# Clearing of the aggregate tables split between the preparation and the edge phase, with a shorter early phase of the scatter-adds

A Trainium2 kernel in raw Bass, reviewed for correctness before it was run.

## The reference

~~~python
import numpy as np
import jax
import jax.numpy as jnp
def _softmax(x, axis=-1):
    return jax.nn.softmax(x, axis=axis)
def _gelu(x):
    return jax.nn.gelu(x, approximate=True)
def _silu(x):
    return jax.nn.silu(x)
def _sigmoid(x):
    return jax.nn.sigmoid(x)
def _layernorm(x, axis=-1, eps=1e-05):
    m = jnp.mean(x, axis=axis, keepdims=True)
    v = jnp.var(x, axis=axis, keepdims=True)
    return (x - m) / jnp.sqrt(v + eps)
def _scatter_add(tgt, idx, src, axis=0):
    return tgt.at[idx].add(src)
def _segment_sum(src, seg, n):
    return jax.ops.segment_sum(src, seg, n)
kernel_name = 'mk_gnn_ffn_d1_gnn_r8_fdf1f8'
def setup_inputs(seed: int=0):
    np.random.seed(seed)
    _w = jnp.asarray
    def _rec_inputs():
        import jax
        import jax.numpy as jnp
        _gk = jax.random.key(seed)
        x = -0.0002117 + 1 * jax.random.normal(jax.random.fold_in(_gk, 1), (12500, 256), jnp.float32)
        _s = jax.random.randint(jax.random.fold_in(_gk, 2), (100000,), 0, 12500, jnp.int32)
        _d = jax.random.randint(jax.random.fold_in(_gk, 3), (100000,), 0, 12500, jnp.int32)
        _loop = jnp.arange(12500, dtype=jnp.int32)
        src = jnp.concatenate([_s, _d, _loop])
        dst = jnp.concatenate([_d, _s, _loop])
        _o = jnp.argsort(dst, stable=True)
        src = src[_o]
        dst = dst[_o]
        edge_weight = jax.random.uniform(jax.random.fold_in(_gk, 12), (212500,), jnp.float32, 0.0, 1)
        return (x, src, dst, edge_weight)
    x, src, dst, edge_weight = _rec_inputs()
    def _L0_gnn_setup():
        import jax, jax.numpy as jnp
        import numpy as np
        N_NODES = 12500
        N_EDGES = 400000
        IN_C = 256
        OUT_C = 256
        key = jax.random.key(seed)
        k1, k2, k3, k4, k5 = jax.random.split(key, 5)
        limit = float(np.sqrt(6.0 / (IN_C + OUT_C)))
        W = jax.random.uniform(k2, (IN_C, OUT_C), jnp.float32, -limit, limit)
        return {'x': jax.random.normal(k1, (N_NODES, IN_C), jnp.float32), 'W': W, 'bias': jnp.zeros((OUT_C,), jnp.float32), 'edge_row': jax.random.randint(k3, (N_EDGES,), 0, N_NODES, jnp.int32), 'edge_col': jax.random.randint(k4, (N_EDGES,), 0, N_NODES, jnp.int32), 'edge_val': jax.random.uniform(k5, (N_EDGES,), jnp.float32)}
    _L0_gnn_all = _L0_gnn_setup()
    _L0_gnn_in = {k: v for k, v in _L0_gnn_all.items() if k in ('W', 'bias')}
    del _L0_gnn_all
    def _L0_ffn_setup():
        import jax, jax.numpy as jnp
        import numpy as np
        B, S, D = (8, 512, 256)
        H = 4 * D
        CAPACITY = 0.5
        key = jax.random.key(seed)
        ks = jax.random.split(key, 6)
        x = jax.random.normal(ks[0], (B, S, D), dtype=jnp.float32)
        attention_mask = jnp.zeros((B, 1, 1, S), dtype=jnp.float32)
        wr = jax.random.normal(ks[1], (D, 1), dtype=jnp.float32) * 0.02
        br = jnp.zeros((1,), dtype=jnp.float32)
        w1 = jax.random.normal(ks[2], (D, H), dtype=jnp.float32) * 0.02
        b1 = jnp.zeros((H,), dtype=jnp.float32)
        w2 = jax.random.normal(ks[3], (H, D), dtype=jnp.float32) * 0.02
        b2 = jnp.zeros((D,), dtype=jnp.float32)
        return {'x': x, 'attention_mask': attention_mask, 'wr': wr, 'br': br, 'w1': w1, 'b1': b1, 'w2': w2, 'b2': b2}
    _L0_ffn_all = _L0_ffn_setup()
    _L0_ffn_in = {k: v for k, v in _L0_ffn_all.items() if k in ('attention_mask', 'wr', 'br', 'w1', 'b1', 'w2', 'b2')}
    del _L0_ffn_all
    return {'x': x, 'src': src, 'dst': dst, 'edge_weight': edge_weight, 'L0_gnn_W': _L0_gnn_in['W'], 'L0_gnn_bias': _L0_gnn_in['bias'], 'L0_ffn_attention_mask': _L0_ffn_in['attention_mask'], 'L0_ffn_wr': _L0_ffn_in['wr'], 'L0_ffn_br': _L0_ffn_in['br'], 'L0_ffn_w1': _L0_ffn_in['w1'], 'L0_ffn_b1': _L0_ffn_in['b1'], 'L0_ffn_w2': _L0_ffn_in['w2'], 'L0_ffn_b2': _L0_ffn_in['b2']}
def reference(x, src, dst, edge_weight, L0_gnn_W, L0_gnn_bias, L0_ffn_attention_mask, L0_ffn_wr, L0_ffn_br, L0_ffn_w1, L0_ffn_b1, L0_ffn_w2, L0_ffn_b2):
    import jax
    import jax.numpy as jnp
    def _L0_gnn_ref(x, W, bias, edge_row, edge_col, edge_val):
        import jax, jax.numpy as jnp
        import numpy as np
        N_NODES = 12500
        N_EDGES = 400000
        IN_C = 256
        OUT_C = 256
        h = x @ W
        msgs = h[edge_col] * edge_val[:, None]
        agg = jax.ops.segment_sum(msgs, edge_row, num_segments=N_NODES)
        return agg + bias
    def _L0_ffn_ref(x, attention_mask, wr, br, w1, b1, w2, b2):
        import jax, jax.numpy as jnp
        import numpy as np
        B, S, D = (8, 512, 256)
        H = 4 * D
        CAPACITY = 0.5
        b, s, d = x.shape
        weights = (jnp.einsum('bsd,do->bso', x, wr) + br)[..., 0]
        k = max(1, int(CAPACITY * s))
        kk = k - 1 if k > 1 else 1
        _, idx = jax.lax.top_k(weights, k)
        sel_idx = idx[:, :kk]
        sel = jnp.take_along_axis(x, sel_idx[:, :, None], axis=1)
        h = jax.nn.gelu(jnp.einsum('bkd,dh->bkh', sel, w1) + b1)
        y = jnp.einsum('bkh,hd->bkd', h, w2) + b2
        w_sel = jnp.take_along_axis(weights, sel_idx, axis=1)
        y = y * w_sel[..., None]
        batch_idx = jnp.arange(b)[:, None]
        processed = jnp.zeros_like(x).at[batch_idx, sel_idx].set(y)
        return processed + x
    x = x + _L0_gnn_ref(_layernorm(x, axis=-1), L0_gnn_W, L0_gnn_bias, src, dst, edge_weight)
    x = x + _L0_ffn_ref(_layernorm(x, axis=-1)[None], L0_ffn_attention_mask, L0_ffn_wr, L0_ffn_br, L0_ffn_w1, L0_ffn_b1, L0_ffn_w2, L0_ffn_b2)[0]
    return x
_drawn_inputs = setup_inputs
def setup_inputs(seed=0):
    import zlib
    import numpy as np
    out = dict(_drawn_inputs(seed))
    spreads = {'L0_gnn_bias': (0.0, 0.1), 'L0_ffn_b1': (0.0, 0.8), 'L0_ffn_b2': (0.0, 0.8)}
    factors = {'L0_ffn_wr': 6.09, 'L0_ffn_w1': 6.145, 'L0_ffn_w2': 5.744}
    for name, (base, spread) in spreads.items():
        noise = np.random.default_rng([zlib.crc32(name.encode()), seed]).standard_normal(out[name].shape)
        drawn = base * np.exp(spread * noise) if base else spread * noise
        out[name] = jnp.asarray(drawn.astype(out[name].dtype))
    for name, factor in factors.items():
        out[name] = (out[name] * factor).astype(out[name].dtype)
    return out
~~~

## The kernel before

This version passed the check below.

Parts that the change does not touch are left out, as marked.

~~~python
from contextlib import ExitStack
import concourse.bass as bass
from concourse import mybir
P = 128
F32 = mybir.dt.float32
F32R = mybir.dt.float32r
BF16 = mybir.dt.bfloat16
I32 = mybir.dt.int32
ALU = mybir.AluOpType
ACT = mybir.ActivationFunctionType
AX = mybir.AxisListType
EPS = 1e-5
TABLES = 4
EARLY = 2
CLEAR_ROWS = 11
EDGES_PER_SUPER = 1024
CH = EDGES_PER_SUPER // P
SUPERS = 2
BATCH = 4
TG = 4
WEIGHTS = 8
NFIELD = 5
SRC, REL, WGT, SPARE, DST = range(NFIELD)
PAIRS = ((0, 0), (0, 1), (1, 0))
def is_zero(value):
    return isinstance(value, int) and value == 0
class Steps:
    def __init__(self, engine, sem):
        self.engine, self.sem, self.base, self.k = engine, sem, 0, 0
    def rebase(self, base):
        self.base, self.k = base, 0
    def wait(self, instruction):
        instruction.then_inc(self.sem, 1)
        self.k += 1
        self.engine.wait_ge(self.sem, self.base + self.k)
def wait_if(engine, sem, value):
    if not isinstance(value, int) or value > 0:
        engine.wait_ge(sem, value)
def build_constants(nc, k, sem):
    g = nc.gpsimd
    st = Steps(g, sem)
    st.wait(g.memset(k["ident"][:], 0.0))
    st.wait(g.affine_select(out=k["ident"][:], in_=k["ident"][:], compare_op=ALU.not_equal, fill=1.0,
                            base=0, pattern=[[-1, P]], channel_multiplier=1))
    st.wait(g.memset(k["lower"][:], 1.0))
    st.wait(g.affine_select(out=k["lower"][:], in_=k["lower"][:], compare_op=ALU.is_gt, fill=0.0,
                            base=0, pattern=[[-1, P]], channel_multiplier=1))
    st.wait(g.memset(k["before"][:], 1.0))
    st.wait(g.affine_select(out=k["before"][:], in_=k["before"][:], compare_op=ALU.is_gt, fill=0.0,
# ... lines 50 to 55 left out
    st.wait(g.memset(k["eps"][:], EPS))
    st.wait(g.memset(k["zero"][:], 0.0))
    return st.k
def build(nc, x, src, dst, wgt, W, bias, wr, br, w1, b1, w2, b2, out):
    N, D = x.shape
    E = src.shape[0]
    H = w1.shape[1]
    KD, KH = D // P, H // P
    NT = -(-N // P)
    LAST = N - (NT - 1) * P
    GROUPS = NT // TG
    TAIL = NT - GROUPS * TG
    S = -(-E // EDGES_PER_SUPER)
    S += S % SUPERS
    Q = S // SUPERS
    OVER = S * EDGES_PER_SUPER - E
    BATCHES = SUPERS * CH // BATCH
    NCH = SUPERS * CH
    KEPT = max(1, int(0.5 * N)) - 1
    SLOTS = -(-KEPT // P)
    SG = SLOTS // TG
    STAIL = SLOTS - SG * TG
    assert Q <= P and OVER < EDGES_PER_SUPER and GROUPS % 2 == 0 and TAIL and SG % 2 == 0 and STAIL == 1
    CLEARS = -(-(N + P) // (P * CLEAR_ROWS))
    ROWS = CLEARS * P * CLEAR_ROWS
    assert ROWS >= N + P and ROWS >= NT * P
    xn_dram = nc.dram_tensor("xn_rows", [NT * P, D], F32, kind="Internal").ap()
    tables = [nc.dram_tensor(f"aggregate{i}", [ROWS, D], F32, kind="Internal").ap() for i in range(TABLES)]
    def tile_rows(a, g, tiles=TG):
        return a[bass.ds(g * (TG * P), tiles * P), :].rearrange("(t p) d -> p t d", p=P)
    with ExitStack() as whole:
        def sb(ctx, name, shape, dt=F32):
            return ctx.enter_context(nc.sbuf_tensor(name, shape, dt))
        def sem(name):
            return whole.enter_context(nc.semaphore(name))
        consts = {
            "ident": sb(whole, "ident", [P, P]),
            "lower": sb(whole, "lower", [P, P]),
# ... lines 94 to 98 left out
        }
        ident, lower, before, ones = (consts[n] for n in ("ident", "lower", "before", "ones"))
        row, col = consts["row"], consts["col"]
        w1_parts = sb(whole, "w1_parts", [P, 2, KD, H], F32R)
        w2_parts = sb(whole, "w2_parts", [P, 2, KH, D], F32R)
        b1_sb = sb(whole, "b1_sb", [P, KH])
        b2_sb = sb(whole, "b2_sb", [P, D])
        wr_sb = sb(whole, "wr_sb", [P, D])
        br_sb = sb(whole, "br_sb", [P, 1])
        bias_sb = sb(whole, "bias_sb", [P, D])
        W_sb = sb(whole, "W_sb", [P, KD, D])
        consts_ready = sem("consts_ready")
        weights_loaded = sem("weights_loaded")
        table_cleared = [sem(f"table_cleared{i}") for i in range(TABLES)]
        table_added = [sem(f"table_added{i}") for i in range(TABLES)]
        CONSTS = 11
        held = sem("held")
        def hold(engine):
            engine.sem_inc(held, 1)
        eps = consts["eps"]
        with ExitStack() as edge_ctx:
            consts["zero"] = sb(edge_ctx, "zero", [P, CLEAR_ROWS * D])
            edges = sb(edge_ctx, "edges", [P, Q + 1, SUPERS, NFIELD, CH])
            window_row = sb(edge_ctx, "window_row", [1, Q + 1, SUPERS], I32)
            flag = sb(edge_ctx, "flag", [1, 1], I32)
            prepare(nc, locals())
            edge_sums(nc, locals())
        with ExitStack() as late:
            kept_row = sb(late, "kept_row", [P, (SG + 2) * TG], I32)
            base_stored = sem("base_stored")
            with ExitStack() as middle:
                base = sb(middle, "base", [P, NT, D])
                wts = sb(middle, "wts", [P, NT])
                combine(nc, locals())
                choose(nc, locals())
            ffn(nc, locals())
def prepare(nc, v):
    (src, dst, wgt, consts, edges, window_row, flag, tables, table_cleared, sem, sb) = (
        v[n] for n in "src dst wgt consts edges window_row flag tables table_cleared sem sb".split())
    N, D, Q, OVER, KD = (v[n] for n in "N D Q OVER KD".split())
    ident, zero, col = consts["ident"], consts["zero"], consts["col"]
    consts_ready, weights_loaded = v["consts_ready"], v["weights_loaded"]
    E1 = EDGES_PER_SUPER
    with ExitStack() as c:
        src_i = sb(c, "src_i", [Q, SUPERS, E1], I32)
        dst_i = sb(c, "dst_i", [Q, SUPERS, E1], I32)
        lists = [sb(c, n, [Q, SUPERS, E1]) for n in ("src_f", "rel_f", "wgt_f", "dst_f")]
        src_f, rel_f, wgt_f, dst_f = lists
        fields = (SRC, REL, WGT, DST)
        lo = sb(c, "lo", [Q, SUPERS])
        hi = sb(c, "hi", [Q, SUPERS])
        spread = sb(c, "spread", [Q, SUPERS])
        first = sb(c, "first", [Q, SUPERS])
        wide = sb(c, "wide", [Q, SUPERS])
        wide_row = sb(c, "wide_row", [1, SUPERS, Q])
        any_wide = sb(c, "any_wide", [1, 1])
        spare = sb(c, "spare", [P, 1])
        w1_sb = sb(c, "w1_sb", [P, KD, v["H"]])
        w2_sb = sb(c, "w2_sb", [P, v["KH"], D])
        BANKS = 4
        turn_ps = [c.enter_context(nc.psum_tensor(f"turn_ps{i}", [P, 4, P], F32)) for i in range(BANKS)]
        src_loaded = sem("src_loaded")
        dst_loaded = sem("dst_loaded")
        wgt_loaded = sem("wgt_loaded")
        lists_ready = sem("lists_ready")
        rel_ready = sem("rel_ready")
        turned = sem("turned")
        turn_copied = sem("turn_copied")
        meta_turned = sem("meta_turned")
        meta_read = sem("meta_read")
        split_step = sem("split_step")
        dve_step = sem("prepare_dve_step")
        NTURN = len(lists) * SUPERS * (CH // 4)
        LIST_DMAS = 4
        block = c.enter_context(nc.Block())
        @block.gpsimd
        def _(pool):
            n = build_constants(nc, consts, consts_ready)
            assert n == v["CONSTS"]
            pool.wait_ge(weights_loaded, 16 * WEIGHTS)
            for n, (w, parts) in enumerate(((w1_sb, v["w1_parts"]), (w2_sb, v["w2_parts"]))):
                nc.gpsimd.tensor_copy(parts[:, 0, :, :], w[:]).then_inc(split_step, 1)
                pool.wait_ge(split_step, n + 1)
                nc.gpsimd.tensor_tensor(parts[:, 1, :, :], w[:], parts[:, 0, :, :].bitcast(F32), ALU.subtract)
        @block.sync
        def _(sp):
            for a, t, loaded in ((dst, dst_i, dst_loaded), (src, src_i, src_loaded), (wgt, wgt_f, wgt_loaded)):
                sp.dma_start(t[0:1, 0, :], a[0:E1].rearrange("(o e) -> o e", o=1)).then_inc(loaded, 16)
                sp.dma_start(t[0:1, 1, :], a[E1 - OVER:2 * E1 - OVER].rearrange("(o e) -> o e", o=1)).then_inc(loaded, 16)
                for q0, q1 in ((1, 8), (8, Q)):
                    sp.dma_start(t[q0:q1, :, :], a[q0 * SUPERS * E1 - OVER:q1 * SUPERS * E1 - OVER]
                                 .rearrange("(q g e) -> q g e", g=SUPERS, e=E1)).then_inc(loaded, 16)
            sp.wait_ge(consts_ready, v["CONSTS"])
            for t in range(TABLES):
                for z in range(v["CLEARS"]):
                    rows = P * CLEAR_ROWS
                    sp.dma_start(tables[t][z * rows:(z + 1) * rows, :].rearrange("(p r) d -> p (r d)", r=CLEAR_ROWS),
                                 zero[:]).then_inc(table_cleared[t], 16)
        @block.scalar
        def _(act):
            for a, t in ((v["w1"].rearrange("(k p) n -> p k n", p=P), w1_sb),
                         (v["w2"].rearrange("(k p) n -> p k n", p=P), w2_sb),
                         (v["W"].rearrange("(k p) n -> p k n", p=P), v["W_sb"]),
                         (v["b2"].partition_broadcast(P), v["b2_sb"]),
                         (v["wr"].rearrange("n o -> (n o)").partition_broadcast(P), v["wr_sb"]),
                         (v["br"].partition_broadcast(P), v["br_sb"]),
                         (v["bias"].partition_broadcast(P), v["bias_sb"])):
                act.dma_start(t[:], a).then_inc(weights_loaded, 16)
            with nc.allow_non_contiguous_dma(reason="the bias of the first product, once"):
                act.dma_start(v["b1_sb"][:], v["b1"].rearrange("(c p) -> p c", p=P)).then_inc(weights_loaded, 16)
            for n in range(NTURN):
                f, g, half = n // (SUPERS * 2), n // 2 % SUPERS, n % 2
                act.wait_ge(turned, n + 1)
                act.activation(edges[:, 0:Q, g, fields[f], 4 * half:4 * half + 4],
                               turn_ps[n % BANKS][:, :, 0:Q].rearrange("p k q -> p q k"), ACT.Copy).then_inc(turn_copied, 1)
        @block.vector
        def _(dve):
            st = Steps(dve, dve_step)
            vec = nc.vector
            vec.memset(edges[:, Q, :, :, :], 0.0)
            vec.memset(window_row[0:1, Q:Q + 1, :], 0)
            dve.wait_ge(dst_loaded, 16 * LIST_DMAS)
            st.wait(vec.tensor_copy(dst_f[:], dst_i[:]))
            vec.tensor_reduce(lo[:], dst_f[:], op=ALU.min, axis=AX.X)
            st.wait(vec.tensor_reduce(hi[:], dst_f[:], op=ALU.max, axis=AX.X))
            st.wait(vec.tensor_scalar(first[:], lo[:], float(N - P), None, ALU.min))
            st.wait(vec.tensor_tensor(spread[:], hi[:], first[:], ALU.subtract))
            vec.tensor_scalar(wide[:], spread[:], float(P), None, ALU.is_ge).then_inc(lists_ready, 1)
            for g in range(SUPERS):
                last = vec.tensor_scalar(rel_f[:, g, :], dst_f[:, g, :], first[:, g:g + 1], None, ALU.subtract)
            last.then_inc(rel_ready, 1)
            dve.wait_ge(src_loaded, 16 * LIST_DMAS)
            vec.tensor_copy(src_f[:], src_i[:]).then_inc(rel_ready, 1)
# ... lines 232 to 245 left out
        def _(pe):
# ... lines 247 to 249 left out
            for g in range(SUPERS):
                t.transpose(turn_ps[0][0:1, g, 0:Q], first[:, g:g + 1], ident[0:Q, 0:Q])
                last = t.transpose(turn_ps[1][0:1, g, 0:Q], wide[:, g:g + 1], ident[0:Q, 0:Q])
            last.then_inc(meta_turned, 1)
# ... lines 254 to 262 left out
def edge_sums(nc, v):
    hold = v['hold']
    (x, consts, edges, window_row, flag, tables, table_cleared, table_added, sem, sb) = (
        v[n] for n in "x consts edges window_row flag tables table_cleared table_added sem sb".split())
    N, D, Q, NCH, BATCHES, ROWS = (v[n] for n in "N D Q NCH BATCHES ROWS".split())
    ident, lower, row = consts["ident"], consts["lower"], consts["row"]
    PER_SUPER = CH // BATCH
    with ExitStack() as c:
        def ps(name, shape):
            return c.enter_context(nc.psum_tensor(name, shape, F32))
        cur = sb(c, "cur", [P, SUPERS, NFIELD, CH])
        same = sb(c, "same", [P, 2, BATCH, P])
        earlier = sb(c, "earlier", [P, BATCH, P])
        dups = sb(c, "dups", [P, BATCH])
        moved = sb(c, "moved", [P, BATCH])
        pick = sb(c, "pick", [P, 2, BATCH, P])
        mix_sb = sb(c, "mix_sb", [P, 2, BATCH, P])
        raw = sb(c, "raw", [P, SUPERS, D])
        window = sb(c, "window", [P, SUPERS, D])
        stats = sb(c, "stats", [P, BATCH, 6])
        mv = sb(c, "mv", [P, BATCH, 2])
        std = sb(c, "std", [P, BATCH])
        gathered = sb(c, "gathered", [P, SUPERS, CH, D])
        target = sb(c, "target", [P, SUPERS, CH], I32)
        put_row = sb(c, "put_row", [P, NCH], I32)
        msg = sb(c, "msg", [P, 2 * BATCH, D])
        src_ps = [ps(f"src_ps{i}", [P, BATCH, P]) for i in range(2)]
        mix_ps = [ps(f"mix_ps{i}", [P, BATCH, P]) for i in range(2)]
        msg_ps = [ps(f"msg_ps{i}", [P, 2, D]) for i in range(4)]
        cur_ready = sem("cur_ready")
        src_turned = sem("src_turned")
        picked = sem("picked")
        rows_ready = sem("rows_ready")
        mix_done = sem("mix_done")
        mix_copied = sem("mix_copied")
        msg_done = sem("msg_done")
        msg_copied = sem("msg_copied")
        window_loaded = [sem(f"window_loaded{i}") for i in range(SUPERS)]
        target_ready = sem("target_ready")
        window_ready = sem("window_ready")
        mv_ready = sem("mv_ready")
        std_ready = sem("std_ready")
        rows_gathered = [sem(f"rows_gathered{i}") for i in range(SUPERS)]
        edge_step = sem("edge_dve_step")
        block = c.enter_context(nc.Block())
        def steps(engine, body):
            for q in range(EARLY + 1):
                body(q)
            with engine.Fori(EARLY + 1, Q) as q:
                body(q)
        def place(t, j):
            if isinstance(t, int) and t < EARLY * BATCHES:
                return j % (TABLES // 2), 2 * t + j // (TABLES // 2)
            return j, t + (EARLY * BATCHES if j < TABLES // 2 else -EARLY * BATCHES)
        def wait_added(engine, t, j):
            table, adds = place(t, j)
            engine.wait_ge(table_added[table], 16 * (adds + 1))
        def vector_body(dve, general):
            vec = nc.vector
            st = Steps(dve, edge_step)
            def window_stats(q, g):
                dve.wait_ge(window_loaded[g], 16 * (q + 1))
                return vec.bn_stats(stats[:, 0, :], raw[:, g, :])
            def window_norm(q, g):
                wait_if(dve, msg_done, 2 * PER_SUPER * (SUPERS * q + g - 1))
                vec.tensor_scalar(window[:, g, :], raw[:, g, :], mv[:, 0, 0:1], std[:, 0:1],
                                  ALU.subtract, ALU.mult).then_inc(window_ready, 1)
            def norm_gathered(q, g, hb):
                t = PER_SUPER * (SUPERS * q + g) + hb
                if hb == 0:
                    dve.wait_ge(rows_gathered[g], 16 * CH * (q + 1))
                rows = gathered[:, g, hb * BATCH:(hb + 1) * BATCH, :]
                for k in range(BATCH):
                    last = vec.bn_stats(stats[:, k, :], rows[:, k, :])
                st.wait(last)
                hold(dve)
                for k in range(BATCH):
                    last = vec.bn_aggr(mv[:, k, :], stats[:, k, :])
                last.then_inc(mv_ready, 1)
                dve.wait_ge(std_ready, t + 1)
                st.wait(vec.reciprocal(std[:], std[:]))
                for k in range(BATCH):
                    last = vec.tensor_scalar(rows[:, k, :], rows[:, k, :], mv[:, k, 0:1], std[:, k:k + 1],
                                             ALU.subtract, ALU.mult)
                last.then_inc(window_ready, 1)
            def body(q):
                for g in range(SUPERS):
                    dve.wait_ge(cur_ready, SUPERS * q + g + 1)
# ... lines 351 to 400 left out
            if not general:
                st.wait(window_stats(0, 0))
                vec.bn_aggr(mv[:, 0, :], stats[:, 0, :]).then_inc(mv_ready, 1)
            first = st.k
            for q in range(EARLY + 1):
                body(q)
                assert st.k == first + (q + 1) * a_step
            with dve.Fori(EARLY + 1, Q) as q:
                st.rebase(first + q * a_step)
                body(q)
        @block.vector
        def _(dve):
# ... lines 413 to 417 left out
        def tensor_body(pe, general):
# ... lines 419 to 434 left out
            def message(t, q, bt):
# ... lines 436 to 442 left out
                for half in range(2):
# ... lines 444 to 450 left out
                    last.then_inc(msg_done, 1)
            def body(q):
                first = is_zero(q)
                for bt in range(BATCHES):
                    t = BATCHES * q + bt
                    sources(q, bt)
                    if general:
                        if not (first and bt < 1):
                            message(t - 1, q if bt >= 1 else q - 1, (bt - 1) % BATCHES)
                        continue
                    if not (first and bt < 1):
                        mix(t - 1, (bt - 1) % BATCHES)
                    if not (first and bt < 2):
                        message(t - 2, q if bt >= 2 else q - 1, (bt - 2) % BATCHES)
            steps(pe, body)
            end = BATCHES * Q
            if general:
# ... lines 468 to 479 left out
        def scalar_body(act, general):
# ... lines 481 to 496 left out
                act.activation(cur[:, ng, :, :], edges[:, bass.ds(nq, 1), ng, :, :]
                               .rearrange("p o f k -> p (o f) k"), ACT.Copy).then_inc(cur_ready, 1)
            def root(n, k):
                act.wait_ge(mv_ready, n + 1)
                act.activation(std[:, 0:k], mv[:, 0:k, 1], ACT.Sqrt, bias=v["eps"][:]).then_inc(std_ready, 1)
            def body(q):
                first = is_zero(q)
                for bt in range(BATCHES):
                    t = BATCHES * q + bt
                    if bt % PER_SUPER == 0:
                        next_fields(q, bt // PER_SUPER)
                    if general:
                        root(t, BATCH)
                        msg_copy(t, q, bt)
                        continue
                    if bt % PER_SUPER == 1:
                        root(SUPERS * q + bt // PER_SUPER + 1, 1)
                    mix_copy(t, bt)
                    if not (first and bt < 1):
                        msg_copy(t - 1, q, (bt - 1) % BATCHES)
            act.activation(cur[:, 0, :, :], edges[:, 0, 0, :, :], ACT.Copy).then_inc(cur_ready, 1)
            if not general:
                root(0, 1)
            steps(act, body)
            if not general:
                msg_copy(BATCHES * Q - 1, Q - 1, BATCHES - 1)
        @block.scalar
        def _(act):
            wide = act.value_load(flag[0:1, 0:1], min_val=0, max_val=1)
            with act.If(wide):
                scalar_body(act, True)
            with act.Else():
                scalar_body(act, False)
        @block.sync
        def _(sp):
            wide = sp.value_load(flag[0:1, 0:1], min_val=0, max_val=1)
            with sp.If(wide):
                sp.nop()
            with sp.Else():
                def load_window(q, g):
                    wait_if(sp, window_ready, SUPERS * (q - 1) + g + 1)
                    r0 = sp.value_load(window_row[0:1, bass.ds(q, 1), g], min_val=0, max_val=N - P)
                    sp.dma_start(raw[:, g, :], x[bass.ds(r0, P), :]).then_inc(window_loaded[g], 16)
                def body(q):
                    load_window(q, 1)
                    load_window(q + 1, 0)
                load_window(0, 0)
                steps(sp, body)
        def add_to_table(pool, q, bt):
            t = BATCHES * q + bt
            pool.wait_ge(rows_ready, t + 1)
            for j in range(BATCH):
                if j % 2 == 0:
                    pool.wait_ge(msg_copied, 2 * t + j // 2 + 1)
                table, adds = place(t, j)
                if is_zero(adds):
                    pool.wait_ge(table_cleared[table], 16 * v["CLEARS"])
                wait_if(pool, table_added[table], 16 * adds)
                slot = bt * BATCH + j
                hold(pool)
                pool.indirect_dma_start(
                    out=tables[table], out_offset=bass.IndirectOffsetOnAxis(ap=put_row[:, slot:slot + 1], axis=0),
                    in_=msg[:, (bt % 2) * BATCH + j, :], in_offset=None,
                    compute_op=ALU.add).then_inc(table_added[table], 16)
        def gather_rows(pool, q, g):
            pool.wait_ge(target_ready, SUPERS * q + g + 1)
            wait_if(pool, msg_done, 2 * PER_SUPER * (SUPERS * (q - 1) + g + 1))
            for k in range(CH):
                hold(pool)
                pool.indirect_dma_start(
                    out=gathered[:, g, k, :], out_offset=None, in_=x,
                    in_offset=bass.IndirectOffsetOnAxis(ap=target[:, g, k:k + 1], axis=0)).then_inc(rows_gathered[g], 16)
        @block.gpsimd
        def _(pool):
            wide = pool.value_load(flag[0:1, 0:1], min_val=0, max_val=1)
            with pool.If(wide):
                def general_body(q):
                    for g in range(SUPERS):
                        gather_rows(pool, q, g)
                        for hb in range(PER_SUPER):
                            if g == 0 and not is_zero(q):
                                add_to_table(pool, q - 1, (SUPERS - 1) * PER_SUPER + hb)
                            elif g > 0:
                                add_to_table(pool, q, (g - 1) * PER_SUPER + hb)
                steps(pool, general_body)
                for hb in range(PER_SUPER):
                    add_to_table(pool, Q - 1, (SUPERS - 1) * PER_SUPER + hb)
            with pool.Else():
                def body(q):
                    for bt in range(BATCHES):
                        add_to_table(pool, q, bt)
                steps(pool, body)
            for j in range(BATCH):
                wait_added(pool, (Q - 1) * BATCHES + BATCHES - 1, j)
def combine(nc, v):
    hold = v['hold']
    (x, xn_dram, tables, sem, sb, base, wts, wr_sb, br_sb, bias_sb, tile_rows) = (
        v[n] for n in "x xn_dram tables sem sb base wts wr_sb br_sb bias_sb tile_rows".split())
    N, D, GROUPS, TAIL, LAST, NT, KD, W_sb = (v[n] for n in "N D GROUPS TAIL LAST NT KD W_sb".split())
    ident = v["consts"]["ident"]
    with ExitStack() as c:
        parts = sb(c, "parts", [P, 2, TABLES, TG, D])
        xb = sb(c, "xb", [P, 2, TG, D])
        x1 = sb(c, "x1", [P, 2, TG, D])
# ... lines 601 to 607 left out
        aggT_ps = [c.enter_context(nc.psum_tensor(f"aggT_ps{i}", [P, KD, TG * P], F32)) for i in range(2)]
        sum_ps = [c.enter_context(nc.psum_tensor(f"sum_ps{i}", [P, TG, D], F32)) for i in range(2)]
# ... lines 610 to 615 left out
        PAIRS_OF_GROUPS = GROUPS // 2
# ... lines 617 to 627 left out
        @block.sync
        def _(sp):
            def load_parts(i, b, tiles=TG):
                wait_if(sp, sums_turned, 2 * i + b - 1)
                for j in range(TABLES):
                    sp.dma_start(parts[:, b, j, 0:tiles, :], tile_rows(tables[j], 2 * i + b, tiles)).then_inc(parts_loaded[b], 16)
            def load_x(i, b, tiles=TG):
                wait_if(sp, x1_ready, 2 * i + b - 1)
                if tiles == TG:
                    sp.dma_start(xb[:, b, :, :], tile_rows(x, 2 * i + b)).then_inc(x_loaded[b], 16)
                else:
                    n0 = GROUPS * TG * P
                    sp.dma_start(xb[:, b, 0:tiles - 1, :], x[n0:n0 + (tiles - 1) * P, :]
                                 .rearrange("(t p) d -> p t d", p=P)).then_inc(x_loaded[b], 16)
                    sp.dma_start(xb[0:LAST, b, tiles - 1, :], x[N - LAST:N, :]).then_inc(x_loaded[b], 16)
            def body(i):
                load_parts(i + 1, 0)
                load_x(i, 1)
# ... lines 646 to 649 left out
            load_parts(0, 1)
            body(0)
            with sp.Fori(1, PAIRS_OF_GROUPS - 1) as i:
                body(i)
            load_parts(PAIRS_OF_GROUPS, 0, TAIL)
            load_x(PAIRS_OF_GROUPS - 1, 1)
            load_x(PAIRS_OF_GROUPS, 0, TAIL)
        @block.tensor
        def _(pe):
            def turn_sums(i, b, tiles=TG):
# ... lines 660 to 662 left out
                for t in range(tiles):
                    for k in range(KD):
                        last = nc.tensor.transpose(aggT_ps[b][:, k, t * P:(t + 1) * P], parts[:, b, 0, t, k * P:(k + 1) * P],
                                                   ident[:])
                last.then_inc(sums_turned, 1)
# ... lines 668 to 688 left out
        def _(act):
# ... lines 690 to 695 left out
            def aggT_copy(i, b, tiles=TG):
# ... lines 697 to 699 left out
                act.activation(aggT[:, b, :, 0:tiles * P], aggT_ps[b][:, :, 0:tiles * P], ACT.Copy).then_inc(aggT_copied, 1)
            def body(i):
                aggT_copy(i, 1)
                root(i, 0)
# ... lines 704 to 708 left out
            aggT_copy(0, 0)
            body(0)
            with act.Fori(1, PAIRS_OF_GROUPS - 1) as i:
                body(i)
            last = PAIRS_OF_GROUPS - 1
            aggT_copy(last, 1)
# ... lines 715 to 725 left out
        def _(pool):
            def add_pair(i, b, tiles=TG):
                pool.wait_ge(parts_loaded[b], 16 * TABLES * (i + 1))
                nc.gpsimd.tensor_tensor(parts[:, b, 2, 0:tiles, :], parts[:, b, 2, 0:tiles, :], parts[:, b, 3, 0:tiles, :],
                                        ALU.add).then_inc(pair_added, 1)
            def add_bias(i, b, tiles=TG):
# ... lines 732 to 742 left out
            add_pair(0, 1)
            def body(i):
                add_pair(i + 1, 0)
                if not isinstance(i, int):
# ... lines 747 to 751 left out
                add_bias(i + 1, 0)
            body(0)
            with pool.Fori(1, PAIRS_OF_GROUPS - 1) as i:
                body(i)
            last = PAIRS_OF_GROUPS - 1
            add_pair(last + 1, 0, TAIL)
# ... lines 758 to 765 left out
        def _(dve):
# ... lines 767 to 770 left out
            def add_parts(i, b, tiles=TG):
                g = 2 * i + b
                dve.wait_ge(parts_loaded[b], 16 * TABLES * (i + 1))
                part = parts[:, b, :, 0:tiles, :]
                st.wait(vec.tensor_tensor(part[:, 0], part[:, 0], part[:, 1], ALU.add))
                dve.wait_ge(pair_added, g + 1)
# ... lines 777 to 792 left out
            def normalise(i, b, tiles=TG):
# ... lines 794 to 808 left out
                else:
                    vec.tensor_scalar(wts[:, NT - tiles:NT - 1], wcur[:, 0:tiles - 1], br_sb[:], None, ALU.add)
                    vec.tensor_scalar(wts[0:LAST, NT - 1:NT], wcur[0:LAST, tiles - 1:tiles], br_sb[0:LAST, :], None, ALU.add)
            def body(i):
                add_parts(i + 1, 0)
                statistics(i, 0)
# ... lines 815 to 820 left out
            add_parts(0, 1)
            body(0)
            first, a_step = st.k, 6 + 2
            with dve.Fori(1, PAIRS_OF_GROUPS - 1) as i:
                st.rebase(first + (i - 1) * a_step)
                body(i)
                assert st.k == a_step
            last_pair = PAIRS_OF_GROUPS - 1
            st.rebase(first + (last_pair - 1) * a_step)
            add_parts(last_pair + 1, 0, TAIL)
            statistics(last_pair, 0)
# ... lines 832 to 837 left out
def choose(nc, v):
    (out, sem, sb, base, wts, kept_row, consts) = (v[n] for n in "out sem sb base wts kept_row consts".split())
    N, D, NT, LAST, KEPT, SLOTS, base_stored = (v[n] for n in "N D NT LAST KEPT SLOTS base_stored".split())
    before, ones, row, col = (consts[n] for n in ("before", "ones", "row", "col"))
    DIGITS, RADIX = 8, 4
    PART = 14
    assert NT % PART == 0
    with ExitStack() as c:
        def ps(name, shape):
            return c.enter_context(nc.psum_tensor(name, shape, F32))
# ... lines 848 to 852 left out
        cand = sb(c, "cand", [P, RADIX - 1])
        steps = sb(c, "steps", [P, RADIX - 1])
        found = [sb(c, f"found{i}", [P, 1]) for i in range(2)]
        unit = [sb(c, f"unit{i}", [P, 1]) for i in range(2)]
# ... lines 857 to 892 left out
        @block.sync
        def _(sp):
            sp.dma_start(out[0:N - LAST, :].rearrange("(t p) d -> p t d", p=P), base[:, 0:NT - 1, :]).then_inc(base_stored, 16)
            sp.dma_start(out[N - LAST:N, :], base[0:LAST, NT - 1, :]).then_inc(base_stored, 16)
            sp.wait_ge(base_stored, 32)
        @block.gpsimd
        def _(pool):
# ... lines 900 to 911 left out
        def _(pe):
# ... lines 913 to 917 left out
            t.matmul(all_ps[:], lhsT=ones_b[:], rhs=above[:], start=True, stop=True)
            for n, mask in enumerate((tied, chosen)):
                pe.wait_ge(ready, n + 1)
                t.matmul(col_ps[:], lhsT=mask[:], rhs=ones_b[:, 0:1], start=True, stop=True).then_inc(summed, 1)
# ... lines 922 to 933 left out
        def _(dve):
# ... lines 935 to 949 left out
            for half in range(2):
# ... lines 951 to 955 left out
                st.wait(vec.tensor_scalar(cand[:], row[:, 1:RADIX], float(RADIX ** (DIGITS - 1)), None, ALU.mult))
                first = st.base + st.k
                with dve.Fori(0, DIGITS // 2) as i:
                    st.rebase(first + i * 6)
                    for odd in range(2):
                        old, new = odd, 1 - odd
# ... lines 962 to 965 left out
                        st.wait(vec.tensor_scalar(unit[new][:], unit[old][:], 1.0 / RADIX, None, ALU.mult))
                        vec.tensor_scalar(steps[:], row[:, 1:RADIX], unit[new][:], found[old][:], ALU.mult, ALU.add)
                        dve.wait_ge(totalled, 2 * i + (DIGITS * half + odd + 1))
                        st.wait(vec.tensor_scalar(reached[:], tot_ps[:], float(KEPT), 0.0, ALU.is_ge, ALU.add, accum_out=digit[:]))
                        vec.scalar_tensor_tensor(out=found[new][:], in0=digit[:], scalar=unit[old][:], in1=found[old][:],
                                                 op0=ALU.mult, op1=ALU.add)
                        st.wait(vec.scalar_tensor_tensor(out=cand[:], in0=digit[:].to_broadcast([P, RADIX - 1]),
                                                         scalar=unit[old][:], in1=steps[:], op0=ALU.mult, op1=ALU.add))
                st.rebase(first + DIGITS * 3)
            top = found[0]
            vec.tensor_scalar(above[:], key[1][:], top[:], None, ALU.is_gt)
# ... lines 977 to 1007 left out
def ffn(nc, v):
    hold = v['hold']
    (out, xn_dram, sem, sb, kept_row, consts, w1_parts, w2_parts, b1_sb, b2_sb, wr_sb, br_sb) = (
        v[n] for n in "out xn_dram sem sb kept_row consts w1_parts w2_parts b1_sb b2_sb wr_sb br_sb".split())
    N, D, NT, KD, KH, KEPT, SLOTS, SG = (v[n] for n in "N D NT KD KH KEPT SLOTS SG".split())
    ident = consts["ident"]
    LAST_SLOTS = KEPT - (SLOTS - 1) * P
    with ExitStack() as c:
        def ps(name, shape):
            return c.enter_context(nc.psum_tensor(name, shape, F32))
# ... lines 1018 to 1044 left out
        HALF = SG // 2
# ... lines 1046 to 1080 left out
        def _(dve):
# ... lines 1082 to 1125 left out
            take_from(1, 1)
            first = st.k
            with dve.Fori(1, HALF) as i:
                st.rebase(first + (i - 1) * a_step)
                split_hidden(i - 1, 1)
                scale(i - 1, 0)
# ... lines 1132 to 1137 left out
                assert st.k == a_step
            st.rebase(first + (HALF - 1) * a_step)
            split_hidden(HALF - 1, 1)
            scale(HALF - 1, 0)
# ... lines 1142 to 1146 left out
        def _(pe):
# ... lines 1148 to 1156 left out
            def up(i, b, tiles=TG):
                g = 2 * i + b
                pe.wait_ge(xgT_ready, g + 1)
                for m in range(KH):
                    wait_if(pe, gelu_done, KH * g + m - 1)
                    for n, (k, (pw, px)) in enumerate((k, p) for k in range(KD) for p in PAIRS):
                        last = t.matmul(up_ps[m % 2][:, 0:tiles * P], lhsT=w1_parts[:, pw, k, m * P:(m + 1) * P],
                                        rhs=xgT[:, b, px, k, 0:tiles * P], start=(n == 0), stop=(n == KD * len(PAIRS) - 1))
                    last.then_inc(up_done, 1)
            def down(i, b, tiles=TG):
                g = 2 * i + b
                wait_if(pe, y_ready, g - 1)
                for j in range(tiles):
                    for n, (m, (pw, px)) in enumerate((m, p) for m in range(KH) for p in PAIRS):
                        if j == 0 and n % len(PAIRS) == 0:
                            pe.wait_ge(hidden_ready, KH * g + m + 1)
# ... lines 1173 to 1206 left out
_INS = ["x", "src", "dst", "edge_weight", "L0_gnn_W", "L0_gnn_bias", "L0_ffn_wr", "L0_ffn_br", "L0_ffn_w1",
        "L0_ffn_b1", "L0_ffn_w2", "L0_ffn_b2"]
_OUTS = [((12500, 256), "float32")]
def kernel(**inputs):
# ... lines 1211 to 1216 left out
    for name in _INS:
        a = _np.ascontiguousarray(inputs[name])
        arrays[f"in_{name}"] = a
        args.append(nc.dram_tensor(f"in_{name}", a.shape, _mybir.dt.from_np(a.dtype), kind="ExternalInput").ap())
    for i, (shape, dtype) in enumerate(_OUTS):
        args.append(nc.dram_tensor(f"out_{i}", shape, _mybir.dt.from_np(_np.dtype(dtype)), kind="ExternalOutput").ap())
# ... lines 1223 to 1226 left out
~~~

## The change

The preparation now clears only tables 0 and 1, so the edge phase can start sooner. Tables 2 and 3 are cleared from the sync queue during the edge phase, after the first window loads, by a helper that keeps about two clears outstanding so that window loads and scatter-adds are not held up behind them. `EARLY` falls from 2 to 1, so only the first trip confines its adds to tables 0 and 1, and all four tables are used from the second trip on.

~~~diff
--- before.py
+++ after.py
@@ -10,9 +10,9 @@
 ACT = mybir.ActivationFunctionType
 AX = mybir.AxisListType
 EPS = 1e-5
 TABLES = 4
-EARLY = 2
+EARLY = 1
 CLEAR_ROWS = 11
 EDGES_PER_SUPER = 1024
 CH = EDGES_PER_SUPER // P
 SUPERS = 2
@@ -131,8 +131,12 @@
                 wts = sb(middle, "wts", [P, NT])
                 combine(nc, locals())
                 choose(nc, locals())
             ffn(nc, locals())
+def clear(sp, v, t, z):
+    rows = P * CLEAR_ROWS
+    sp.dma_start(v["tables"][t][z * rows:(z + 1) * rows, :].rearrange("(p r) d -> p (r d)", r=CLEAR_ROWS),
+                 v["consts"]["zero"][:]).then_inc(v["table_cleared"][t], 16)
 def prepare(nc, v):
     (src, dst, wgt, consts, edges, window_row, flag, tables, table_cleared, sem, sb) = (
         v[n] for n in "src dst wgt consts edges window_row flag tables table_cleared sem sb".split())
     N, D, Q, OVER, KD = (v[n] for n in "N D Q OVER KD".split())
@@ -188,13 +192,11 @@
                 for q0, q1 in ((1, 8), (8, Q)):
                     sp.dma_start(t[q0:q1, :, :], a[q0 * SUPERS * E1 - OVER:q1 * SUPERS * E1 - OVER]
                                  .rearrange("(q g e) -> q g e", g=SUPERS, e=E1)).then_inc(loaded, 16)
             sp.wait_ge(consts_ready, v["CONSTS"])
-            for t in range(TABLES):
+            for t in range(TABLES // 2):
                 for z in range(v["CLEARS"]):
-                    rows = P * CLEAR_ROWS
-                    sp.dma_start(tables[t][z * rows:(z + 1) * rows, :].rearrange("(p r) d -> p (r d)", r=CLEAR_ROWS),
-                                 zero[:]).then_inc(table_cleared[t], 16)
+                    clear(sp, v, t, z)
         @block.scalar
         def _(act):
             for a, t in ((v["w1"].rearrange("(k p) n -> p k n", p=P), w1_sb),
                          (v["w2"].rearrange("(k p) n -> p k n", p=P), w2_sb),
@@ -304,10 +306,10 @@
         std_ready = sem("std_ready")
         rows_gathered = [sem(f"rows_gathered{i}") for i in range(SUPERS)]
         edge_step = sem("edge_dve_step")
         block = c.enter_context(nc.Block())
-        def steps(engine, body):
-            for q in range(EARLY + 1):
+        def steps(engine, body, first=0):
+            for q in range(first, EARLY + 1):
                 body(q)
             with engine.Fori(EARLY + 1, Q) as q:
                 body(q)
         def place(t, j):
@@ -528,11 +530,18 @@
             with act.Else():
                 scalar_body(act, False)
         @block.sync
         def _(sp):
+            def clear_rest():
+                parts = [(t, z) for t in range(TABLES // 2, TABLES) for z in range(v["CLEARS"])]
+                for n, (t, z) in enumerate(parts):
+                    if n >= 2:
+                        t2, z2 = parts[n - 2]
+                        sp.wait_ge(table_cleared[t2], 16 * (z2 + 1))
+                    clear(sp, v, t, z)
             wide = sp.value_load(flag[0:1, 0:1], min_val=0, max_val=1)
             with sp.If(wide):
-                sp.nop()
+                clear_rest()
             with sp.Else():
                 def load_window(q, g):
                     wait_if(sp, window_ready, SUPERS * (q - 1) + g + 1)
                     r0 = sp.value_load(window_row[0:1, bass.ds(q, 1), g], min_val=0, max_val=N - P)
@@ -540,9 +549,11 @@
                 def body(q):
                     load_window(q, 1)
                     load_window(q + 1, 0)
                 load_window(0, 0)
-                steps(sp, body)
+                body(0)
+                clear_rest()
+                steps(sp, body, 1)
         def add_to_table(pool, q, bt):
             t = BATCHES * q + bt
             pool.wait_ge(rows_ready, t + 1)
             for j in range(BATCH):
~~~

## The check

The check is the build for the chip, then a run in the instruction-level simulator with its race detector on. The run must end, and the outputs must be finite and agree with the reference within bounds. The ways it can end:

A. it passes
B. a data race: two accesses to the same memory (SBUF, PSUM or DRAM) that nothing orders, a PSUM bank conflict among them
C. a semaphore race: a wait that different increments can meet, or an increment or clear that is not ordered with a wait and can change what the wait sees
D. deadlock or hang: instructions wait on each other for ever, whether the build finds the cycle, the simulator stops, or the run times out
E. NaN or inf turns up in an output or on the way
F. wrong values: finite, but they differ from the reference by more than the check allows
G. a read of memory that was never written or still holds another tile's data, or an access out of bounds
H. the build refuses the kernel: no space, an operand or instruction that the hardware rules do not allow, or a check of the builder such as low-precision accumulation
I. the chip stops the program with an error

## The review, before the run

Sizes first. N = 12500 gives CLEARS = ceil(12628 / 1408) = 9 per table. E = 212500 gives S = 208, Q = 104 and BATCHES = 4.

**Table placement with `EARLY = 1`.** For t = 0..3, `place` puts j on table j % 2 with adds = 2t + j // 2, so tables 0 and 1 receive adds 0..7. At t = 4, tables 0 and 1 continue at 4 + 4 = 8 and tables 2 and 3 start at 4 - 4 = 0. The counts join up.

`steps` peels q = 0 and 1, so t = 4 is still a Python integer. `is_zero(adds)` therefore fires and the pool waits for `16 * v["CLEARS"]` = 144 on tables 2 and 3. The loop starts at q = 2, t = 8. A symbolic look-back of up to four batches gives t >= 4, where the second formula of `place` is valid. The same margin held before the change. Safe.

**DRAM order.** The clears write the tables before the adds, and the pool's wait for 144 covers all nine clears of each table. `combine` reads after the pool's `wait_added` calls and the end of the block. The general branch makes the same 18 clears and uses the same `add_to_table`. Safe.

**`zero`.** It lives in `edge_ctx`, so it is still allocated during `edge_sums`. It was written in the earlier block behind `consts_ready`. Its memory is reused only after the edge block, by which time the pool has waited for every clear. Safe.

**Deadlock.** `clear_rest` waits only on its own DMAs. Before it, `body(0)` needs `window_ready` >= 1, which depends on loads already issued. The pool may stall at t = 4 until the clears end, but the clears wait for no compute. `steps(sp, body, 1)` continues with q = 1 and then the loop from 2, so no window is loaded twice or skipped. Safe.

**Vector step counts.** `st.rebase(first + q * a_step)` is a function of q, so moving the loop start from 3 to 2 keeps it consistent. Names used by `clear` (`tables`, `consts`, `table_cleared`) are all in `v`. The access patterns are the old ones. Numerics change only in the order of the adds.

**The place that deserves the least trust** is the throttle in `clear_rest`: `sp.wait_ge(table_cleared[t2], 16 * (z2 + 1))`, taken when n >= 2.

At n = 2, clears (2, 0) and (2, 1) are both issued and nothing has waited for either. Each adds 16 to `table_cleared[2]`. The wait asks for 16, meant as "clear (2, 0) has landed". Clear (2, 1) can supply that 16 alone, or the two can supply it in parts.

At n = 3 the wait is for 32 with (2, 1) and (2, 2) possibly outstanding, and so on up to z2 = 7. Only n = 10, which asks for the full 144, is unambiguous. Table 3 repeats the pattern from n = 11.

Sharing the sync queue does not settle it. The Trainium skill, "DMA: Bandwidth & Descriptors", says DMA completion is not FIFO per issuing engine, and that two DMAs in flight on one semaphore can satisfy a wait meant for the first.

The rest of the visible kernel avoids this pattern. `window_loaded`, `parts_loaded` and `x_loaded` are split per buffer although all are issued from sync. `rows_gathered`, `dst_loaded` and `weights_loaded` are waited for only at a full group's total. The old code waited on `table_cleared` only at 144.

No data depends on the throttle, so the values would be right. A detector that checks which increments can meet a wait should still object. Two alternating semaphores for the throttle, or waiting for each clear before the next, would remove the ambiguity. The main route to a pass is a detector that treats same-queue DMAs as completing in order.

Chances: A 0.17, B 0.03, C 0.74, D 0.02, E 0.003, F 0.01, G 0.007, H 0.015, I 0.005.

Forecast: C

## The result

The version failed with a semaphore race.

~~~text
SemaphoreRace: SP (I-2316) waits for semaphore $104 table_cleared2 >= 16, which can be met by SP (I-2313) (incremented it to 16) and also by SP (I-2314) (incremented it to 32): on hardware the wait may pass after either.
~~~

## The repair

A later version passed the same check. Against the failing version:

~~~diff
--- before.py
+++ after.py
@@ -526,24 +526,22 @@
         def _(act):
             wide = act.value_load(flag[0:1, 0:1], min_val=0, max_val=1)
             with act.If(wide):
                 scalar_body(act, True)
             with act.Else():
                 scalar_body(act, False)
         @block.sync
         def _(sp):
             def clear_rest():
-                parts = [(t, z) for t in range(TABLES // 2, TABLES) for z in range(v["CLEARS"])]
-                for n, (t, z) in enumerate(parts):
-                    if n >= 2:
-                        t2, z2 = parts[n - 2]
-                        sp.wait_ge(table_cleared[t2], 16 * (z2 + 1))
-                    clear(sp, v, t, z)
+                for z in range(v["CLEARS"]):
+                    for t in range(TABLES // 2, TABLES):
+                        wait_if(sp, table_cleared[t], 16 * z)
+                        clear(sp, v, t, z)
             wide = sp.value_load(flag[0:1, 0:1], min_val=0, max_val=1)
             with sp.If(wide):
                 clear_rest()
             with sp.Else():
                 def load_window(q, g):
                     wait_if(sp, window_ready, SUPERS * (q - 1) + g + 1)
                     r0 = sp.value_load(window_row[0:1, bass.ds(q, 1), g], min_val=0, max_val=N - P)
                     sp.dma_start(raw[:, g, :], x[bass.ds(r0, P), :]).then_inc(window_loaded[g], 16)
                 def body(q):
~~~

## Why

The fault is the throttle in `clear_rest`:

- `if n >= 2:`
- `t2, z2 = parts[n - 2]`
- `sp.wait_ge(table_cleared[t2], 16 * (z2 + 1))`

The list `parts` holds all nine clears of table 2 first, then all nine of table 3. Neighbouring clears therefore increment the same semaphore, except at the change from table 2 to table 3.

The first wait comes at n = 2. By then the sync queue has issued clear (2, 0) and clear (2, 1), and it has waited for neither. Each adds 16 to `table_cleared[2]` when it completes. The wait asks for 16, meaning "clear (2, 0) has landed".

The message describes this wait. A wait for `table_cleared2 >= 16` occurs at one place in that list only, at n = 2. The message names two increments, one to 16 and one to 32, which are the two clears issued before it. In the simulated run they counted up in that order, but no wait orders their increments. Either DMA, or parts of both, can supply the 16, so passing the wait does not show which clear has finished, or that one has.

The other waits are built the same way. Before clear n, n clears of table 2 have been issued and the wait asks for n - 1 of them, for n = 2 to 9. Clear n = 10 waits for 144, which is all nine clears of table 2, and that wait is unambiguous. For n = 11 to 17 table 3 repeats the pattern. So 15 of the 16 waits are ambiguous, and the message reports the first.

The repair changes the loop order and the wait. It takes `for z in range(v["CLEARS"]):` outside and `for t in range(TABLES // 2, TABLES):` inside, with `wait_if(sp, table_cleared[t], 16 * z)` before each clear.

When clear (t, z) is about to be issued, exactly z clears have been issued on `table_cleared[t]`. The wait asks for 16 * z, the sum of all of them. No increment that is already issued can take the count past the awaited value, and none can be missing when it is reached. At z = 0 `wait_if` emits nothing.

This cures the fault and does not merely silence the check. Each wait now means that all earlier clears of that table have landed. Up to two clears still stay outstanding, one per table: when clear (2, z) is issued, of the earlier clears only (3, z - 1) can still be in flight.

Each table still receives nine clears, so the pool's `pool.wait_ge(table_cleared[table], 16 * v["CLEARS"])` is met at 144 as before.

The rest of the change has nothing to do with the failure. The repaired version passed with it unaltered:

- `EARLY = 1`
- the `first` argument of `steps`
- the peeled `body(0)`
- the shortened clearing loop in `prepare`
- the helper `clear`

The evidence leaves two things open. `clear_rest()` stands in both arms of the `wide` test, and the message does not say which arm holds the reported wait. The effect of the split clearing on run time is not run.

## On a chip

The ambiguous wait would not corrupt data on a chip: the clears write zeros to disjoint rows, and the pool adds to a table only after its full count of 144, as the code shows. By the Trainium skill's page "DMA: Bandwidth & Descriptors", two DMAs in flight on one semaphore can meet a wait meant for the first, so the throttle could pass with an earlier clear unfinished and leave more than two incomplete. That is a loss of pacing only; no run on a chip is shown.

## The review in hindsight

The review forecast C and named the line at fault, and the semaphore and the value that the tool then reported. The deciding step was to count what was issued but not yet waited for at n = 2: "Each adds 16 to `table_cleared[2]`. The wait asks for 16", with two clears in flight.

It did not let the shared sync queue close the matter. It also compared the new wait with the older waits on `table_cleared`, which had asked only for the total of 144. It separated the harmless data order from the ambiguous count, which kept B and F low.

The first of its two suggested cures, two alternating semaphores, is in effect what the repair does with the two that already exist. The main doubt it named, whether the detector treats DMAs of one queue as completing in order, was answered by the result for this wait: here it does not order their increments.

## What to carry to other kernels

When a change adds a throttle of the form "wait for n - 2, then issue n" on DMAs, compare the awaited value with the sum of all increments issued so far on that semaphore. If more has been issued than is awaited, and the extra was issued without a wait for what is counted, a later DMA can meet the wait, and sharing one issuing queue does not order the completions. Give each in-flight slot its own semaphore, and check that every wait on it asks for everything issued on it so far, or that what it leaves out is issued only behind a wait for what it counts. This applies even where the wait protects no data, because the check refuses it all the same.
